# A change to a kernel

A Trainium2 kernel in raw Bass. Each change is traced through the code before it is run; then its result is given, and at the end why.

## The inputs

From the reference program:

~~~python
kernel_name = 'mk_adj_seq_d1_adj_r2_011d78'
_drawn_inputs = setup_inputs
def setup_inputs(seed: int=0):
    np.random.seed(seed)
    _w = jnp.asarray
    def _rec_inputs():
        import jax
        import jax.numpy as jnp
        _gk = jax.random.key(seed)
        x = -0.0005207 + 1.001 * jax.random.normal(jax.random.fold_in(_gk, 1), (8192, 128), jnp.float32)
        _a = jax.random.bernoulli(jax.random.fold_in(_gk, 2), 0.000488281, (8192, 8192))
        _a = jnp.logical_or(_a, jnp.swapaxes(_a, -1, -2))
        _a = jnp.logical_or(_a, jnp.eye(8192, dtype=bool))
        adj = _a.astype(jnp.int32)
        return (x, adj)
    x, adj = _rec_inputs()
    def _L0_gnn_setup():
        import jax, jax.numpy as jnp
        import numpy as np
        B, D = (4096, 128)
        EPS = 1e-05
        NEG_SLOPE = 0.2
        FILL_VAL = -1000000000.0
        def _layer_norm(x, gamma, beta):
            mu = jnp.mean(x, axis=-1, keepdims=True)
            var = jnp.mean(jnp.square(x - mu), axis=-1, keepdims=True)
            return (x - mu) * jax.lax.rsqrt(var + EPS) * gamma + beta
        key = jax.random.key(seed)
        ks = jax.random.split(key, 8)
        h = jax.random.normal(ks[0], (B, D), dtype=jnp.float32)
        adj = jax.random.randint(ks[1], (B, B), 0, 2, dtype=jnp.int32)
        W_w = jax.random.normal(ks[2], (D, D), dtype=jnp.float32) / np.sqrt(D)
        a1 = jax.random.normal(ks[3], (D,), dtype=jnp.float32) / np.sqrt(2 * D)
        a2 = jax.random.normal(ks[4], (D,), dtype=jnp.float32) / np.sqrt(2 * D)
        gamma = 1.0 + 0.02 * jax.random.normal(ks[5], (D,), dtype=jnp.float32)
        beta = 0.02 * jax.random.normal(ks[6], (D,), dtype=jnp.float32)
        return {'h': h, 'adj': adj, 'W_w': W_w, 'a1': a1, 'a2': a2, 'gamma': gamma, 'beta': beta}
    _L0_gnn_all = _L0_gnn_setup()
    _L0_gnn_in = {k: v for k, v in _L0_gnn_all.items() if k in ('W_w', 'a1', 'a2', 'gamma', 'beta')}
    del _L0_gnn_all
    return {'x': x, 'adj': adj, 'L0_gnn_W_w': _L0_gnn_in['W_w'], 'L0_gnn_a1': _L0_gnn_in['a1'], 'L0_gnn_a2': _L0_gnn_in['a2'], 'L0_gnn_gamma': _L0_gnn_in['gamma'], 'L0_gnn_beta': _L0_gnn_in['beta']}
def setup_inputs(seed=0):
    import zlib
    import numpy as np
    out = dict(_drawn_inputs(seed))
    spreads = {}
    factors = {}
    for name, (base, spread) in spreads.items():
        noise = np.random.default_rng([zlib.crc32(name.encode()), seed]).standard_normal(out[name].shape)
        drawn = base * np.exp(spread * noise) if base else spread * noise
        out[name] = jnp.asarray(drawn.astype(out[name].dtype))
    for name, factor in factors.items():
        out[name] = (out[name] * factor).astype(out[name].dtype)
    return out
~~~

## The kernel

This version passes the check below.

~~~python
from contextlib import ExitStack
from functools import partial
import concourse.bass as bass
from concourse import mybir
F32 = mybir.dt.float32
F32R = mybir.dt.float32r
BF16 = mybir.dt.bfloat16
I32 = mybir.dt.int32
U16 = mybir.dt.uint16
ALU = mybir.AluOpType
ACT = mybir.ActivationFunctionType
AX_X = mybir.AxisListType.X
RMAX = bass.bass_isa.ReduceOp.max
P = 128
N = 8192
D = 128
NB = N // P
SLOPE = 0.2
EPS = 1e-5
TINY = 1e-37
GB = 4
GI = GB * P
NG = N // GI
PAIR = 2
STEPS = NB // PAIR
CS = 4
CJ = CS * PAIR * P
BUFS = 4
BODY = CS * BUFS
BODIES = STEPS // BODY
SLOTS = 4
LOOK = SLOTS
DC = D + 2
TW = DC + D
DB = D + 1
CONV = 1
SPLIT = 256
XB = 8
XG = NB // XB
PER_BANK = 3
BANKS = (XB + PER_BANK - 1) // PER_BANK
PIECE = NB // 4
def gat_kernel(nc, x, adj, w, a1, a2, gamma, beta, out):
    ctx = ExitStack()
    with ctx:
        def sb(name, shape, dt=F32):
            return ctx.enter_context(nc.sbuf_tensor(name, shape, dt))
        def sem(name):
            return ctx.enter_context(nc.semaphore(name))
        adj_sb = sb("adj_sb", [P, BUFS, GB * CJ], I32)
        adj_bf = sb("adj_bf", [P, SLOTS, GB, PAIR * P], BF16)
        table = sb("table", [P, NB, TW], F32R)
        table_b = sb("table_b", [P, NB, DB], BF16)
        p_rows = sb("p_rows", [P, 2, GI])
        wgt = sb("wgt", [P, SLOTS, PAIR * GI])
        wgt_h = sb("wgt_h", [P, SLOTS, PAIR * GI], F32R)
        wgt_l = sb("wgt_l", [P, SLOTS, PAIR * GI], BF16)
        sums = sb("sums", [P, GB, TW])
        work = sb("work", [P, GB, D])
        x_res = sb("x_res", [P, GB, D])
        ident_bf = sb("ident_bf", [P, P], BF16)
        zeros = sb("zeros", [P, P], BF16)
        a_sb = sb("a_sb", [P, 2])
        gamma_sb = sb("gamma_sb", [P, D])
        beta_sb = sb("beta_sb", [P, D])
        top = sb("top", [P, 2])
        q_cols = sb("q_cols", [P, NB])
        g_cols = sb("g_cols", [P, NB])
        den = sb("den", [P, GB])
        rden = sb("rden", [P, GB])
        stats = sb("stats", [P, GB, 6])
        mean_sum = sb("mean_sum", [P, GB])
        mean_gap = sb("mean_gap", [P, GB])
        sq_sum = sb("sq_sum", [P, GB])
        var_eps = sb("var_eps", [P, GB])
        neg_mean = sb("neg_mean", [P, GB])
        rstd = sb("rstd", [P, GB])
        shift = sb("shift", [P, GB])
        minus_half = sb("minus_half", [P, GB])
        at_ps = ctx.enter_context(nc.psum_tensor("at_ps", [P, SLOTS, 512], F32))
        acc = ctx.enter_context(nc.psum_tensor("acc", [P, GB, 512], F32))
        p_dram = nc.dram_tensor("p_dram", [NB, P], F32, kind="Internal").ap()
        agg = sums[:, :, 0:D]
        spare = sums[:, :, :].rearrange("p b k -> p (b k)")
        w_sb, ident, p_t = spare[:, 0:D], spare[:, D:2 * D], spare[0:NB, 2 * D:2 * D + P]
        wt = spare[:, 3 * D:3 * D + DC]
        s_cols = spare[:, 4 * D + 2:4 * D + 2 + 2 * NB].rearrange("p (b o) -> p b o", o=2)
        gap = spare[:, 5 * D + 2:5 * D + 2 + NB]
        rise = spare[:, 5 * D + 2 + NB:5 * D + 2 + 2 * NB]
        p_cols = spare[:, 6 * D + 2:6 * D + 2 + NB]
        x_st = [wgt[:, u, :].rearrange("p (b k) -> p b k", b=XB) for u in range(2)]
        xt_sb = [wgt[:, 2 + u, :] for u in range(2)]
        xt_ps = [at_ps[:, 2 * u:2 * u + 2, :].rearrange("p a k -> p (a k)") for u in range(2)]
        misc = acc[:, BANKS, :]
        wh = adj_sb[:, 2:4, :].bitcast(F32).rearrange("p a (b k) -> p (a b) k", k=D)
        qh_all, ql_all = table[:, :, 0:D], table[:, :, DC:DC + D]
        w_loaded = sem("w_loaded")
        affine_loaded = sem("affine_loaded")
        x_loaded = [sem(f"x_loaded{u}") for u in range(2)]
        x_turned = sem("x_turned")
        xt_ready = sem("xt_ready")
        wh_ps = sem("wh_ps")
        wh_ready = sem("wh_ready")
        ident_zero = sem("ident_zero")
        consts_ready = sem("consts_ready")
        wt_ps = sem("wt_ps")
        wt_ready = sem("wt_ready")
        top_part = sem("top_part")
        top_ready = sem("top_ready")
        gap_ready = sem("gap_ready")
        factors_ready = sem("factors_ready")
        p_turned = sem("p_turned")
        p_t_ready = sem("p_t_ready")
        p_stored = sem("p_stored")
        p_loaded = sem("p_loaded")
        scaled = sem("scaled")
        qh_ready = sem("qh_ready")
        table_dve = sem("table_dve")
        table_pool = sem("table_pool")
        adj_loaded = [sem(f"adj_loaded{k}") for k in range(BUFS)]
        conv_act = sem("conv_act")
        conv_dve = sem("conv_dve")
        at_ready = sem("at_ready")
        e_ready = sem("e_ready")
        eh_ready = sem("eh_ready")
        el_dve = sem("el_dve")
        el_pool = sem("el_pool")
        used = sem("used")
        group_done = sem("group_done")
        acc_free = sem("acc_free")
        numer_ready = sem("numer_ready")
        den_ready = sem("den_ready")
        rden_ready = sem("rden_ready")
        agg_ready = sem("agg_ready")
        neg_ready = sem("neg_ready")
        elu_ready = sem("elu_ready")
        elu_sum = sem("elu_sum")
        x_res_loaded = sem("x_res_loaded")
        y_ready = sem("y_ready")
        stats_ready = sem("stats_ready")
        pair_ready = sem("pair_ready")
        moment_ready = sem("moment_ready")
        var_ready = sem("var_ready")
        rstd_ready = sem("rstd_ready")
        shift_ready = sem("shift_ready")
        norm_ready = sem("norm_ready")
        gamma_done = sem("gamma_done")
        out_ready = sem("out_ready")
        out_stored = sem("out_stored")
        def xacc_of(b):
            c = (b % PER_BANK) * DC
            return acc[:, b // PER_BANK, c:c + DC]
        def blocks_in(bank):
            return min(PER_BANK, XB - bank * PER_BANK)
        def rows_of(t, first, blocks):
            return t[bass.ds(first * P, blocks * P), :].rearrange("(b p) k -> p b k", p=P)
        def ahead_of(s):
            a = s + LOOK
            return (a // CS) % BUFS, a % CS, a // BODY
        def columns(t, buf, k, lo, hi):
            c = k * PAIR * P
            return t[:, buf, :].rearrange("p (b j) -> p b j", b=GB)[:, lo:hi, c:c + PAIR * P]
        block = ctx.enter_context(nc.Block())
        @block.sync
        def _(sp):
            def load_chunk(g, c, buf):
                src = adj[bass.ds(g * GI, GI), bass.ds(c * CJ, CJ)].rearrange("(b p) j -> p b j", p=P)
                sp.dma_start(adj_sb[:, buf, :].rearrange("p (b j) -> p b j", b=GB), src).then_inc(adj_loaded[buf], 16)
            def load_quad(g, quad):
                for k in range(BUFS):
                    sp.wait_ge(conv_act, g * STEPS + (quad * BUFS + k - BUFS + 1) * CS)
                    sp.wait_ge(conv_dve, g * STEPS + (quad * BUFS + k - BUFS + 1) * CS)
                    load_chunk(g, quad * BUFS + k, k)
            def load_p(g):
                row = p_dram[bass.ds(g * GB, GB), :].rearrange("(o b) p -> o (b p)", o=1)
                sp.dma_start(p_rows[:, bass.ds(g % 2, 1), :],
                             row.broadcast_to([P, GI])).then_inc(p_loaded, 16)
            def load_x(g):
                sp.wait_ge(y_ready, g * GB)
                sp.dma_start(x_res[:, :, :], rows_of(x, g * GB, GB)).then_inc(x_res_loaded, 16)
            def store(g):
                sp.wait_ge(out_ready, g * GB + GB)
                sp.dma_start(rows_of(out, g * GB, GB), work[:, :, :]).then_inc(out_stored, 16)
            sp.dma_start(w_sb[:, :], w).then_inc(w_loaded, 16)
            sp.dma_start(a_sb[:, 0:1], a1.rearrange("(k o) -> k o", o=1)).then_inc(w_loaded, 16)
            sp.dma_start(a_sb[:, 1:2], a2.rearrange("(k o) -> k o", o=1)).then_inc(w_loaded, 16)
            for u in range(2):
                sp.dma_start(x_st[u], rows_of(x, u * XB, XB)).then_inc(x_loaded[u], 16)
            with sp.Fori(1, XG // 2) as n:
                for u in range(2):
                    sp.wait_ge(x_turned, n * 2 + (u - 1))
                    sp.dma_start(x_st[u], rows_of(x, (n * 2 + u) * XB, XB)).then_inc(x_loaded[u], 16)
            sp.dma_start(gamma_sb[:, :], gamma.partition_broadcast(P)).then_inc(affine_loaded, 16)
            sp.dma_start(beta_sb[:, :], beta.partition_broadcast(P)).then_inc(affine_loaded, 16)
            load_chunk(0, 0, 0)
            load_chunk(0, 1, 1)
            sp.wait_ge(p_t_ready, 1)
            sp.dma_start(p_dram, p_t[:, :]).then_inc(p_stored, 16)
            sp.wait_ge(p_stored, 16)
            load_p(0)
            sp.wait_ge(table_dve, 5)
            sp.wait_ge(table_pool, 2)
            load_chunk(0, 2, 2)
            load_chunk(0, 3, 3)
            load_quad(0, 1)
            load_p(1)
            load_quad(1, 0)
            load_x(0)
            with sp.Fori(1, NG - 1) as g:
                load_quad(g, 1)
                sp.wait_ge(e_ready, g * STEPS)
                load_p(g + 1)
                load_quad(g + 1, 0)
                load_x(g)
                store(g - 1)
            load_quad(NG - 1, 1)
            load_x(NG - 1)
            store(NG - 2)
            store(NG - 1)
            sp.wait_ge(out_stored, 16 * NG + 16)
        @block.tensor
        def _(pe):
            def turn_tiles(slot):
                tile = at_ps[:, slot, :].bitcast(BF16)
                for k in range(PAIR):
                    for b in range(GB):
                        c = (k * GB + b) * P
                        mm = nc.tensor.transpose(tile[:, c:c + P], adj_bf[:, slot, b, k * P:(k + 1) * P], ident_bf[:, :])
                mm.then_inc(at_ready, 1)
            def multiply(step, j, slot):
                pe.wait_ge(eh_ready, step + 1)
                for k in range(PAIR):
                    row = table[:, bass.ds(j + k, 1), :].rearrange("p o k -> p (o k)")
                    for b in range(GB):
                        c = k * GI + b * P
                        nc.tensor.matmul(acc[:, b, 0:TW], wgt_h[:, slot, c:c + P], row,
                                         start=False, stop=False, skip_group_check=True)
                pe.wait_ge(el_dve, step + (SLOTS + 1))
                pe.wait_ge(el_pool, step + (SLOTS + 1))
                for k in range(PAIR):
                    row = table_b[:, bass.ds(j + k, 1), :].rearrange("p o k -> p (o k)")
                    for b in range(GB):
                        c = k * GI + b * P
                        mm = nc.tensor.matmul(acc[:, b, 0:DB], wgt_l[:, slot, c:c + P], row,
                                              start=False, stop=False, skip_group_check=True)
                mm.then_inc(used, 1)
            def turn_ahead(step, slot):
                pe.wait_ge(conv_act, step + (LOOK + 1))
                pe.wait_ge(conv_dve, step + (LOOK + 1))
                pe.wait_ge(e_ready, step + (LOOK - SLOTS + 1))
                turn_tiles(slot)
            def open_group(g):
                for b in range(GB):
                    pe.wait_ge(acc_free, g * GB + (b + 1))
                    nc.tensor.matmul(acc[:, b, 0:2], zeros[:, :], zeros[:, 0:2], start=True, stop=False,
                                     skip_group_check=True)
            def close_group():
                for b in range(GB):
                    mm = nc.tensor.matmul(acc[:, b, 0:2], zeros[:, :], zeros[:, 0:2], start=False, stop=True,
                                          skip_group_check=True)
                mm.then_inc(group_done, 1)
            def body_steps(g, body, ahead=BODY):
                for s in range(BODY):
                    step = g * STEPS + body * BODY + s
                    multiply(step, (body * BODY + s) * PAIR, s % SLOTS)
                    if s < ahead:
                        turn_ahead(step, s % SLOTS)
            pe.wait_ge(consts_ready, 4)
            pe.wait_ge(w_loaded, 16 * 3)
            nc.tensor.transpose(misc[:, 0:D], w_sb[:, :], ident[:, :])
            nc.tensor.matmul(misc[:, D:DC], w_sb[:, :], a_sb[:, :], start=True, stop=True).then_inc(wt_ps, 1)
            pe.wait_ge(wt_ready, 1)
            def turn_x(m, u, pair, first):
                pe.wait_ge(x_loaded[u], pair * 16 + 16)
                if not first:
                    pe.wait_ge(xt_ready, m - 1)
                for b in range(XB):
                    mm = nc.tensor.transpose(xt_ps[u][:, b * P:(b + 1) * P], x_st[u][:, b, :], ident[:, :])
                mm.then_inc(x_turned, 1)
            def project(m, u, first):
                pe.wait_ge(xt_ready, m + 1)
                if not first:
                    pe.wait_ge(wh_ready, m)
                for b in range(XB):
                    mm = nc.tensor.matmul(xacc_of(b), xt_sb[u][:, b * P:(b + 1) * P], wt[:, :], start=True, stop=True)
                mm.then_inc(wh_ps, 1)
            turn_x(0, 0, 0, True)
            turn_x(1, 1, 0, True)
            project(0, 0, True)
            project(1, 1, False)
            with pe.Fori(1, XG // 2) as n:
                turn_x(n * 2, 0, n, False)
                turn_x(n * 2 + 1, 1, n, False)
                project(n * 2, 0, False)
                project(n * 2 + 1, 1, False)
            pe.wait_ge(factors_ready, 3)
            nc.tensor.transpose(misc[0:NB, 0:P], p_cols[:, :], ident[:, :]).then_inc(p_turned, 1)
            for step in range(LOOK):
                if step == 0:
                    pe.wait_ge(xt_ready, XG)
                pe.wait_ge(conv_act, step + 1)
                pe.wait_ge(conv_dve, step + 1)
                turn_tiles(step)
            pe.wait_ge(table_dve, 5)
            pe.wait_ge(table_pool, 2)
            pe.wait_ge(wh_ready, XG)
            pe.wait_ge(p_t_ready, 1)
            with pe.Fori(0, NG - 1) as g:
                open_group(g)
                with pe.Fori(0, BODIES) as body:
                    body_steps(g, body)
                close_group()
            open_group(NG - 1)
            with pe.Fori(0, BODIES - 1) as body:
                body_steps(NG - 1, body)
            body_steps(NG - 1, BODIES - 1, BODY - LOOK)
            close_group()
        @block.scalar
        def _(act):
            def convert(step, buf, k, slot, first=False):
                if not first:
                    act.wait_ge(at_ready, step - (SLOTS - 1))
                nc.scalar.copy(adj_bf[:, slot, CONV:GB, :], columns(adj_sb, buf, k, CONV, GB)).then_inc(conv_act, 1)
            def convert_ahead(g, body, s):
                buf, k, use = ahead_of(s)
                if k == 0:
                    act.wait_ge(adj_loaded[buf], (g * BODIES + body) * 16 + (1 + use) * 16)
                convert(g * STEPS + body * BODY + (s + LOOK), buf, k, s % SLOTS)
            def high_part(step, slot):
                act.wait_ge(e_ready, step + 1)
                act.wait_ge(used, step + 1)
                nc.scalar.copy(wgt_h[:, slot, :], wgt[:, slot, :]).then_inc(eh_ready, 1)
            def take_sums(g):
                act.wait_ge(group_done, g + 1)
                for b in range(GB):
                    nc.scalar.copy(sums[:, b, :], acc[:, b, 0:TW]).then_inc(acc_free, 1)
            def divide(g, b):
                act.wait_ge(rden_ready, g + 1)
                act.wait_ge(numer_ready, g * GB + (b + 1))
                nc.scalar.activation(agg[:, b, :], agg[:, b, :], ACT.Copy, scale=rden[:, b:b + 1]).then_inc(agg_ready, 1)
            def negative(g):
                act.wait_ge(agg_ready, g * GB + GB)
                act.wait_ge(out_stored, g * 16 + 16)
                nc.scalar.activation(work[:, :, :], agg[:, :, :], ACT.Relu, scale=-1.0).then_inc(neg_ready, 1)
            def exponential(g):
                act.wait_ge(neg_ready, g + 1)
                nc.scalar.activation(work[:, :, :], work[:, :, :], ACT.Exp, scale=-1.0).then_inc(elu_ready, 1)
            def positive(g):
                nc.scalar.activation(agg[:, :, :], agg[:, :, :], ACT.Relu).then_inc(elu_ready, 1)
            def normalise(g, b):
                act.wait_ge(shift_ready, g + 1)
                nc.scalar.activation(work[:, b, :], agg[:, b, :], ACT.Identity, scale=rstd[:, b:b + 1],
                                     bias=shift[:, b:b + 1]).then_inc(norm_ready, 1)
            finals = {0: [take_sums], 9: [negative], 11: [exponential], 13: [positive]}
            for b in range(GB):
                finals[4 + b] = [partial(divide, b=b)]
                finals[25 + b] = [partial(normalise, b=b)]
            act.wait_ge(wt_ps, 1)
            nc.scalar.copy(wt[:, :], misc[:, 0:DC]).then_inc(wt_ready, 1)
            def copy_xt(m, u, first):
                act.wait_ge(x_turned, m + 1)
                if not first:
                    act.wait_ge(wh_ps, m - 1)
                nc.scalar.copy(xt_sb[u], xt_ps[u]).then_inc(xt_ready, 1)
            copy_xt(0, 0, True)
            copy_xt(1, 1, True)
            with act.Fori(1, XG // 2) as n:
                for u in range(2):
                    copy_xt(n * 2 + u, u, False)
            act.wait_ge(gap_ready, 2)
            nc.scalar.activation(p_cols[:, :], rise[:, :], ACT.Exp, scale=SLOPE - 1.0).then_inc(factors_ready, 1)
            nc.scalar.activation(q_cols[:, :], gap[:, :], ACT.Exp, scale=SLOPE).then_inc(factors_ready, 1)
            nc.scalar.activation(g_cols[:, :], gap[:, :], ACT.Exp, scale=1.0 - SLOPE).then_inc(factors_ready, 1)
            act.wait_ge(factors_ready, 2)
            nc.scalar.copy(table[:, :, D:D + 1], q_cols[:, :].rearrange("p (b o) -> p b o", o=1)).then_inc(qh_ready, 1)
            act.wait_ge(p_turned, 1)
            nc.scalar.copy(p_t[:, :], misc[0:NB, 0:P]).then_inc(p_t_ready, 1)
            for n in range(NB // PIECE):
                act.wait_ge(scaled, n + 1)
                nc.scalar.copy(qh_all[:, n * PIECE:(n + 1) * PIECE, :],
                               wh[:, n * PIECE:(n + 1) * PIECE, :]).then_inc(qh_ready, 1)
            def steps(g, body, last=None, ahead=BODY):
                for s in range(BODY):
                    if s < ahead:
                        convert_ahead(g, body, s)
                    high_part(g * STEPS + body * BODY + s, s % SLOTS)
                    if last is not None:
                        for final in finals.get(body * BODY + s, []):
                            final(last)
            act.wait_ge(adj_loaded[0], 16)
            for k in range(LOOK):
                convert(k, 0, k, k, first=True)
            with act.Fori(0, BODIES) as body:
                steps(0, body)
            with act.Fori(1, NG - 1) as g:
                for body in range(BODIES):
                    steps(g, body, g - 1)
            steps(NG - 1, 0, NG - 2)
            steps(NG - 1, BODIES - 1, NG - 2, ahead=BODY - LOOK)
            for s in sorted(finals):
                for final in finals[s]:
                    final(NG - 1)
        @block.vector
        def _(dve):
            def convert(step, buf, k, slot, first=False):
                if not first:
                    dve.wait_ge(at_ready, step - (SLOTS - 1))
                nc.vector.tensor_copy(adj_bf[:, slot, 0:CONV, :], columns(adj_sb, buf, k, 0, CONV)).then_inc(conv_dve, 1)
            def convert_ahead(g, body, s):
                buf, k, use = ahead_of(s)
                if k == 0:
                    dve.wait_ge(adj_loaded[buf], (g * BODIES + body) * 16 + (1 + use) * 16)
                convert(g * STEPS + body * BODY + (s + LOOK), buf, k, s % SLOTS)
            def weights(g, step, j, slot):
                dve.wait_ge(at_ready, step + 1)
                dve.wait_ge(el_dve, step + 1)
                dve.wait_ge(el_pool, step + 1)
                for k in range(PAIR):
                    ins = nc.vector.scalar_tensor_tensor(
                        out=wgt[:, slot, k * GI:(k + 1) * GI],
                        in0=p_rows[:, bass.ds(g % 2, 1), :].rearrange("p o i -> p (o i)"),
                        scalar=g_cols[:, bass.ds(j + k, 1)],
                        in1=at_ps[:, slot, :].bitcast(U16)[:, k * GI:(k + 1) * GI],
                        op0=ALU.max, op1=ALU.min)
                ins.then_inc(e_ready, 1)
            def low_part(step, slot):
                dve.wait_ge(eh_ready, step + 1)
                nc.vector.tensor_tensor(wgt_l[:, slot, 0:SPLIT], wgt[:, slot, 0:SPLIT],
                                        wgt_h[:, slot, 0:SPLIT].bitcast(F32), ALU.subtract).then_inc(el_dve, 1)
            def invert(g):
                dve.wait_ge(acc_free, g * GB + 2 * GB)
                nc.vector.scalar_tensor_tensor(out=den[:, :], in0=sums[:, :, D:D + 1].rearrange("p b o -> p (b o)"),
                                               scalar=TINY, in1=sums[:, :, D + 1:DC].rearrange("p b o -> p (b o)"),
                                               op0=ALU.max, op1=ALU.add).then_inc(den_ready, 1)
                dve.wait_ge(den_ready, g + 1)
                nc.vector.reciprocal(rden[:, :], den[:, :]).then_inc(rden_ready, 1)
            def numerator(g, b):
                nc.vector.tensor_tensor(agg[:, b, :], agg[:, b, :], sums[:, b, DC:TW], ALU.add).then_inc(numer_ready, 1)
            def join_elu(g, b):
                dve.wait_ge(elu_ready, g * 2 + 2)
                nc.vector.scalar_tensor_tensor(out=agg[:, b, :], in0=work[:, b, :], scalar=-1.0, in1=agg[:, b, :],
                                               op0=ALU.add, op1=ALU.add).then_inc(elu_sum, 1)
            def residual(g, b):
                dve.wait_ge(elu_sum, g * GB + (b + 1))
                dve.wait_ge(x_res_loaded, g * 16 + 16)
                nc.vector.tensor_tensor(agg[:, b, :], agg[:, b, :], x_res[:, b, :], ALU.add).then_inc(y_ready, 1)
            def statistics(g, b):
                dve.wait_ge(y_ready, g * GB + (b + 1))
                nc.vector.bn_stats(stats[:, b, :], agg[:, b, :]).then_inc(stats_ready, 1)
            def moments(g):
                def stat(k):
                    return stats[:, :, k:k + 1].rearrange("p b o -> p (b o)")
                dve.wait_ge(stats_ready, g * GB + GB)
                nc.vector.tensor_tensor(mean_sum[:, :], stat(1), stat(4), ALU.add).then_inc(pair_ready, 1)
                nc.vector.tensor_tensor(mean_gap[:, :], stat(1), stat(4), ALU.subtract).then_inc(pair_ready, 1)
                nc.vector.tensor_tensor(sq_sum[:, :], stat(2), stat(5), ALU.add).then_inc(pair_ready, 1)
            def moments_end(g):
                dve.wait_ge(pair_ready, g * 3 + 3)
                nc.vector.tensor_scalar(neg_mean[:, :], mean_sum[:, :], -0.5, None, ALU.mult).then_inc(moment_ready, 1)
                nc.vector.tensor_scalar(sq_sum[:, :], sq_sum[:, :], 1.0 / D, EPS, ALU.mult,
                                        ALU.add).then_inc(moment_ready, 1)
                nc.vector.tensor_tensor(mean_gap[:, :], mean_gap[:, :], mean_gap[:, :],
                                        ALU.mult).then_inc(moment_ready, 1)
                dve.wait_ge(moment_ready, g * 3 + 3)
                nc.vector.scalar_tensor_tensor(out=var_eps[:, :], in0=mean_gap[:, :], scalar=0.25, in1=sq_sum[:, :],
                                               op0=ALU.mult, op1=ALU.add).then_inc(var_ready, 1)
            finals = {s: [] for s in range(STEPS)}
            finals[2].append(invert)
            for b in range(GB):
                finals[3 + b].append(partial(numerator, b=b))
                finals[14 + b].append(partial(join_elu, b=b))
                finals[15 + b].append(partial(residual, b=b))
                finals[19 + b].append(partial(statistics, b=b))
            finals[23].append(moments)
            finals[24].append(moments_end)
            def take_wh(m):
                dve.wait_ge(wh_ps, m + 1)
                for r in range(BANKS):
                    k = blocks_in(r)
                    src = acc[:, r, 0:k * DC].rearrange("p (b k) -> p b k", k=DC)
                    nc.vector.tensor_copy(wh[:, bass.ds(m * XB + r * PER_BANK, k), :], src[:, :, 0:D])
                    last = nc.vector.tensor_copy(s_cols[:, bass.ds(m * XB + r * PER_BANK, k), :], src[:, :, D:DC])
                last.then_inc(wh_ready, 1)
            with dve.Fori(0, XG) as m:
                take_wh(m)
            dve.wait_ge(wh_ready, XG)
            s_j = s_cols[:, :, 1:2].rearrange("p b o -> p (b o)")
            s_i = s_cols[:, :, 0:1].rearrange("p b o -> p (b o)")
            nc.vector.reduce_max(top[:, 0:1], s_j, AX_X).then_inc(top_part, 1)
            dve.wait_ge(top_ready, 1)
            nc.vector.tensor_scalar(rise[:, :], s_i, top[:, 1:2], 0.0, ALU.add, ALU.max).then_inc(gap_ready, 1)
            nc.vector.tensor_scalar(gap[:, :], s_j, top[:, 1:2], None, ALU.subtract).then_inc(gap_ready, 1)
            dve.wait_ge(factors_ready, 2)
            for n in range(NB // PIECE):
                lo, hi = n * PIECE, (n + 1) * PIECE
                q_wide = q_cols[:, lo:hi].rearrange("p (b o) -> p b o", o=1).broadcast_to([P, PIECE, D])
                nc.vector.tensor_tensor(wh[:, lo:hi, :], wh[:, lo:hi, :], q_wide, ALU.mult).then_inc(scaled, 1)
            dve.wait_ge(qh_ready, 1)
            nc.vector.tensor_tensor(table[:, :, D + 1:DC], q_cols[:, :].rearrange("p (b o) -> p b o", o=1),
                                    table[:, :, D:D + 1].bitcast(F32), ALU.subtract).then_inc(table_dve, 1)
            nc.vector.tensor_copy(table_b[:, :, D:DB], q_cols[:, :].rearrange("p (b o) -> p b o", o=1)).then_inc(table_dve, 1)
            dve.wait_ge(scaled, NB // PIECE)
            nc.vector.tensor_copy(table_b[:, :, 0:D], wh).then_inc(table_dve, 1)
            for n in range(2):
                dve.wait_ge(qh_ready, n + 2)
                nc.vector.tensor_tensor(ql_all[:, n * PIECE:(n + 1) * PIECE, :], wh[:, n * PIECE:(n + 1) * PIECE, :],
                                        qh_all[:, n * PIECE:(n + 1) * PIECE, :].bitcast(F32),
                                        ALU.subtract).then_inc(table_dve, 1)
            def steps(g, body, first=0, last=None, ahead=BODY):
                for s in range(first, BODY):
                    step = g * STEPS + body * BODY + s
                    if last is not None and body == 0 and s == 0:
                        dve.wait_ge(p_loaded, g * 16 + 16)
                    if s < ahead:
                        convert_ahead(g, body, s)
                    weights(g, step, (body * BODY + s) * PAIR, s % SLOTS)
                    low_part(step - 1, (s - 1) % SLOTS)
                    if last is not None:
                        for final in finals.get(body * BODY + s, []):
                            final(last)
            dve.wait_ge(adj_loaded[0], 16)
            for k in range(LOOK):
                convert(k, 0, k, k, first=True)
            dve.wait_ge(factors_ready, 3)
            dve.wait_ge(p_loaded, 16)
            convert_ahead(0, 0, 0)
            weights(0, 0, 0, 0)
            steps(0, 0, first=1)
            with dve.Fori(1, BODIES) as body:
                steps(0, body)
            with dve.Fori(1, NG - 1) as g:
                for body in range(BODIES):
                    steps(g, body, last=g - 1)
            steps(NG - 1, 0, last=NG - 2)
            steps(NG - 1, BODIES - 1, last=NG - 2, ahead=BODY - LOOK)
            low_part(NG * STEPS - 1, (NG * STEPS - 1) % SLOTS)
            for s in sorted(finals):
                for final in finals[s]:
                    final(NG - 1)
        @block.gpsimd
        def _(pool):
            def low_part(step, slot):
                pool.wait_ge(eh_ready, step + 1)
                nc.gpsimd.tensor_tensor(wgt_l[:, slot, SPLIT:PAIR * GI], wgt[:, slot, SPLIT:PAIR * GI],
                                        wgt_h[:, slot, SPLIT:PAIR * GI].bitcast(F32), ALU.subtract).then_inc(el_pool, 1)
            def deviation(g):
                pool.wait_ge(var_ready, g + 1)
                nc.gpsimd.tensor_tensor(rstd[:, :], var_eps[:, :], minus_half[:, :], ALU.pow).then_inc(rstd_ready, 1)
                pool.wait_ge(rstd_ready, g + 1)
                nc.gpsimd.tensor_tensor(shift[:, :], neg_mean[:, :], rstd[:, :], ALU.mult).then_inc(shift_ready, 1)
            def times_gamma(g, b):
                pool.wait_ge(norm_ready, g * GB + (b + 1))
                nc.gpsimd.tensor_tensor(work[:, b, :], work[:, b, :], gamma_sb[:, :], ALU.mult).then_inc(gamma_done, 1)
            def plus_beta(g, b):
                pool.wait_ge(gamma_done, g * GB + (b + 1))
                nc.gpsimd.tensor_tensor(work[:, b, :], work[:, b, :], beta_sb[:, :], ALU.add).then_inc(out_ready, 1)
            finals = {s: [] for s in range(STEPS)}
            finals[24].append(deviation)
            for b in range(GB):
                finals[26 + b].append(partial(times_gamma, b=b))
                finals[28 + b].append(partial(plus_beta, b=b))
            nc.gpsimd.memset(ident[:, :], 0.0).then_inc(ident_zero, 1)
            pool.wait_ge(ident_zero, 1)
            nc.gpsimd.affine_select(out=ident[:, :], in_=ident[:, :], compare_op=ALU.not_equal, fill=1.0, base=0,
                                    pattern=[[-1, P]], channel_multiplier=1).then_inc(consts_ready, 1)
            pool.wait_ge(consts_ready, 1)
            nc.gpsimd.tensor_copy(ident_bf[:, :], ident[:, :]).then_inc(consts_ready, 1)
            nc.gpsimd.memset(zeros[:, :], 0.0).then_inc(consts_ready, 1)
            nc.gpsimd.memset(minus_half[:, :], -0.5).then_inc(consts_ready, 1)
            pool.sem_inc(el_dve, SLOTS)
            pool.sem_inc(el_pool, SLOTS)
            pool.sem_inc(used, SLOTS)
            pool.sem_inc(acc_free, GB)
            pool.sem_inc(out_stored, 16)
            pool.wait_ge(top_part, 1)
            nc.gpsimd.partition_all_reduce(top[:, 1:2], top[:, 0:1], P, RMAX).then_inc(top_ready, 1)
            for n in range(2, 4):
                pool.wait_ge(qh_ready, n + 2)
                nc.gpsimd.tensor_tensor(ql_all[:, n * PIECE:(n + 1) * PIECE, :], wh[:, n * PIECE:(n + 1) * PIECE, :],
                                        qh_all[:, n * PIECE:(n + 1) * PIECE, :].bitcast(F32),
                                        ALU.subtract).then_inc(table_pool, 1)
            def steps(g, body, last=None):
                for s in range(BODY):
                    low_part(g * STEPS + body * BODY + s, s % SLOTS)
                    if last is not None:
                        for final in finals.get(body * BODY + s, []):
                            final(last)
            pool.wait_ge(affine_loaded, 16 * 2)
            with pool.Fori(0, BODIES) as body:
                steps(0, body)
            with pool.Fori(1, NG) as g:
                for body in range(BODIES):
                    steps(g, body, last=g - 1)
            for s in sorted(finals):
                for final in finals[s]:
                    final(NG - 1)
_INS = ["x", "adj", "L0_gnn_W_w", "L0_gnn_a1", "L0_gnn_a2", "L0_gnn_gamma", "L0_gnn_beta"]
_OUT = ((N, D), "float32")
def kernel(**inputs):
    import numpy as _np
    import concourse.bacc as _bacc
    from concourse import mybir as _mybir
    from concourse.bass_utils import run_bass_kernel_spmd as _run
    nc = _bacc.Bacc("TRN2", target_bir_lowering=False, num_devices=1)
    arrays, args = {}, []
    for name in _INS:
        a = _np.ascontiguousarray(inputs[name])
        arrays[f"in_{name}"] = a
        args.append(nc.dram_tensor(f"in_{name}", a.shape, _mybir.dt.from_np(a.dtype), kind="ExternalInput").ap())
    shape, dtype = _OUT
    out = nc.dram_tensor("out", shape, _mybir.dt.from_np(_np.dtype(dtype)), kind="ExternalOutput").ap()
    gat_kernel(nc, *args, out)
    return _run(nc, [arrays], core_ids=[0]).results[0]["out"]
~~~

## The check

Each version is built for the chip and then run in the instruction-level simulator with its race detector on. The run must end, and the outputs must be finite and agree with the reference within bounds. A version can fail by a data race, a semaphore race, a deadlock, NaN or inf, wrong values, a read of memory that it has not written, or a refusal by the build. The simulator fills memory that was never written with NaN and refuses most reads of bytes that still belong to an earlier tile.

## Change 1, to the kernel above

~~~diff
--- before.py
+++ after.py
@@ -33,7 +33,9 @@
 DC = D + 2
 TW = DC + D
 DB = D + 1
-CONV = 1
+TWO = 2
+LEAD = 5
+CONV = 64
 SPLIT = 256
 XB = 8
 XG = NB // XB
@@ -48,7 +50,7 @@
         def sem(name):
             return ctx.enter_context(nc.semaphore(name))
         adj_sb = sb("adj_sb", [P, BUFS, GB * CJ], I32)
-        adj_bf = sb("adj_bf", [P, SLOTS, GB, PAIR * P], BF16)
+        adj_bf = sb("adj_bf", [P, SLOTS // TWO, GB, TWO * PAIR * P], BF16)
         table = sb("table", [P, NB, TW], F32R)
         table_b = sb("table_b", [P, NB, DB], BF16)
         p_rows = sb("p_rows", [P, 2, GI])
@@ -155,11 +157,13 @@
         def rows_of(t, first, blocks):
             return t[bass.ds(first * P, blocks * P), :].rearrange("(b p) k -> p b k", p=P)
         def ahead_of(s):
-            a = s + LOOK
+            a = s + LEAD
             return (a // CS) % BUFS, a % CS, a // BODY
-        def columns(t, buf, k, lo, hi):
+        def slots_of(a):
+            return adj_bf[:, (a // TWO) % (SLOTS // TWO), :, :]
+        def columns(buf, k):
             c = k * PAIR * P
-            return t[:, buf, :].rearrange("p (b j) -> p b j", b=GB)[:, lo:hi, c:c + PAIR * P]
+            return adj_sb[:, buf, :].rearrange("p (b j) -> p b j", b=GB)[:, :, c:c + TWO * PAIR * P]
         block = ctx.enter_context(nc.Block())
         @block.sync
         def _(sp):
@@ -168,8 +172,8 @@
                 sp.dma_start(adj_sb[:, buf, :].rearrange("p (b j) -> p b j", b=GB), src).then_inc(adj_loaded[buf], 16)
             def load_quad(g, quad):
                 for k in range(BUFS):
-                    sp.wait_ge(conv_act, g * STEPS + (quad * BUFS + k - BUFS + 1) * CS)
-                    sp.wait_ge(conv_dve, g * STEPS + (quad * BUFS + k - BUFS + 1) * CS)
+                    sp.wait_ge(conv_act, g * (STEPS // TWO) + (quad * BUFS + k - BUFS + 1) * (CS // TWO))
+                    sp.wait_ge(conv_dve, g * (STEPS // TWO) + (quad * BUFS + k - BUFS + 1) * (CS // TWO))
                     load_chunk(g, quad * BUFS + k, k)
             def load_p(g):
                 row = p_dram[bass.ds(g * GB, GB), :].rearrange("(o b) p -> o (b p)", o=1)
@@ -220,12 +224,13 @@
             sp.wait_ge(out_stored, 16 * NG + 16)
         @block.tensor
         def _(pe):
-            def turn_tiles(slot):
-                tile = at_ps[:, slot, :].bitcast(BF16)
+            def turn_tiles(a):
+                tile = at_ps[:, a % SLOTS, :].bitcast(BF16)
                 for k in range(PAIR):
                     for b in range(GB):
                         c = (k * GB + b) * P
-                        mm = nc.tensor.transpose(tile[:, c:c + P], adj_bf[:, slot, b, k * P:(k + 1) * P], ident_bf[:, :])
+                        j = (a % TWO * PAIR + k) * P
+                        mm = nc.tensor.transpose(tile[:, c:c + P], slots_of(a)[:, b, j:j + P], ident_bf[:, :])
                 mm.then_inc(at_ready, 1)
             def multiply(step, j, slot):
                 pe.wait_ge(eh_ready, step + 1)
@@ -244,11 +249,14 @@
                         mm = nc.tensor.matmul(acc[:, b, 0:DB], wgt_l[:, slot, c:c + P], row,
                                               start=False, stop=False, skip_group_check=True)
                 mm.then_inc(used, 1)
-            def turn_ahead(step, slot):
-                pe.wait_ge(conv_act, step + (LOOK + 1))
-                pe.wait_ge(conv_dve, step + (LOOK + 1))
-                pe.wait_ge(e_ready, step + (LOOK - SLOTS + 1))
-                turn_tiles(slot)
+            def turn_ahead(g, body, s):
+                a = s + LOOK
+                if a % TWO == 0:
+                    twos = g * (STEPS // TWO) + body * (BODY // TWO)
+                    pe.wait_ge(conv_act, twos + (a // TWO + 1))
+                    pe.wait_ge(conv_dve, twos + (a // TWO + 1))
+                pe.wait_ge(e_ready, g * STEPS + body * BODY + (a - SLOTS + 1))
+                turn_tiles(a)
             def open_group(g):
                 for b in range(GB):
                     pe.wait_ge(acc_free, g * GB + (b + 1))
@@ -264,7 +272,7 @@
                     step = g * STEPS + body * BODY + s
                     multiply(step, (body * BODY + s) * PAIR, s % SLOTS)
                     if s < ahead:
-                        turn_ahead(step, s % SLOTS)
+                        turn_ahead(g, body, s)
             pe.wait_ge(consts_ready, 4)
             pe.wait_ge(w_loaded, 16 * 3)
             nc.tensor.transpose(misc[:, 0:D], w_sb[:, :], ident[:, :])
@@ -298,8 +306,8 @@
             for step in range(LOOK):
                 if step == 0:
                     pe.wait_ge(xt_ready, XG)
-                pe.wait_ge(conv_act, step + 1)
-                pe.wait_ge(conv_dve, step + 1)
+                pe.wait_ge(conv_act, step // TWO + 1)
+                pe.wait_ge(conv_dve, step // TWO + 1)
                 turn_tiles(step)
             pe.wait_ge(table_dve, 5)
             pe.wait_ge(table_pool, 2)
@@ -317,15 +325,20 @@
             close_group()
         @block.scalar
         def _(act):
-            def convert(step, buf, k, slot, first=False):
-                if not first:
-                    act.wait_ge(at_ready, step - (SLOTS - 1))
-                nc.scalar.copy(adj_bf[:, slot, CONV:GB, :], columns(adj_sb, buf, k, CONV, GB)).then_inc(conv_act, 1)
+            def convert(step, buf, k, a):
+                if step is not None:
+                    act.wait_ge(at_ready, step + (TWO - SLOTS))
+                nc.scalar.copy(slots_of(a)[:, :, CONV:TWO * PAIR * P], columns(buf, k)[:, :, CONV:TWO * PAIR * P]).then_inc(conv_act, 1)
             def convert_ahead(g, body, s):
                 buf, k, use = ahead_of(s)
                 if k == 0:
                     act.wait_ge(adj_loaded[buf], (g * BODIES + body) * 16 + (1 + use) * 16)
-                convert(g * STEPS + body * BODY + (s + LOOK), buf, k, s % SLOTS)
+                convert(g * STEPS + body * BODY + (s + LEAD), buf, k, s + LEAD)
+            def convert_first():
+                for a in range(0, LEAD, TWO):
+                    if a % CS == 0:
+                        act.wait_ge(adj_loaded[a // CS], 16)
+                    convert(None if a < SLOTS else a, a // CS, a % CS, a)
             def high_part(step, slot):
                 act.wait_ge(e_ready, step + 1)
                 act.wait_ge(used, step + 1)
@@ -381,36 +394,39 @@
                                wh[:, n * PIECE:(n + 1) * PIECE, :]).then_inc(qh_ready, 1)
             def steps(g, body, last=None, ahead=BODY):
                 for s in range(BODY):
-                    if s < ahead:
+                    if (s + LEAD) % TWO == 0 and s < ahead:
                         convert_ahead(g, body, s)
                     high_part(g * STEPS + body * BODY + s, s % SLOTS)
                     if last is not None:
                         for final in finals.get(body * BODY + s, []):
                             final(last)
-            act.wait_ge(adj_loaded[0], 16)
-            for k in range(LOOK):
-                convert(k, 0, k, k, first=True)
+            convert_first()
             with act.Fori(0, BODIES) as body:
                 steps(0, body)
             with act.Fori(1, NG - 1) as g:
                 for body in range(BODIES):
                     steps(g, body, g - 1)
             steps(NG - 1, 0, NG - 2)
-            steps(NG - 1, BODIES - 1, NG - 2, ahead=BODY - LOOK)
+            steps(NG - 1, BODIES - 1, NG - 2, ahead=BODY - LEAD)
             for s in sorted(finals):
                 for final in finals[s]:
                     final(NG - 1)
         @block.vector
         def _(dve):
-            def convert(step, buf, k, slot, first=False):
-                if not first:
-                    dve.wait_ge(at_ready, step - (SLOTS - 1))
-                nc.vector.tensor_copy(adj_bf[:, slot, 0:CONV, :], columns(adj_sb, buf, k, 0, CONV)).then_inc(conv_dve, 1)
+            def convert(step, buf, k, a):
+                if step is not None:
+                    dve.wait_ge(at_ready, step + (TWO - SLOTS))
+                nc.vector.tensor_copy(slots_of(a)[:, :, 0:CONV], columns(buf, k)[:, :, 0:CONV]).then_inc(conv_dve, 1)
             def convert_ahead(g, body, s):
                 buf, k, use = ahead_of(s)
                 if k == 0:
                     dve.wait_ge(adj_loaded[buf], (g * BODIES + body) * 16 + (1 + use) * 16)
-                convert(g * STEPS + body * BODY + (s + LOOK), buf, k, s % SLOTS)
+                convert(g * STEPS + body * BODY + (s + LEAD), buf, k, s + LEAD)
+            def convert_first():
+                for a in range(0, LEAD, TWO):
+                    if a % CS == 0:
+                        dve.wait_ge(adj_loaded[a // CS], 16)
+                    convert(None if a < SLOTS else a, a // CS, a % CS, a)
             def weights(g, step, j, slot):
                 dve.wait_ge(at_ready, step + 1)
                 dve.wait_ge(el_dve, step + 1)
@@ -511,19 +527,16 @@
                     step = g * STEPS + body * BODY + s
                     if last is not None and body == 0 and s == 0:
                         dve.wait_ge(p_loaded, g * 16 + 16)
-                    if s < ahead:
+                    if (s + LEAD) % TWO == 0 and s < ahead:
                         convert_ahead(g, body, s)
                     weights(g, step, (body * BODY + s) * PAIR, s % SLOTS)
                     low_part(step - 1, (s - 1) % SLOTS)
                     if last is not None:
                         for final in finals.get(body * BODY + s, []):
                             final(last)
-            dve.wait_ge(adj_loaded[0], 16)
-            for k in range(LOOK):
-                convert(k, 0, k, k, first=True)
+            convert_first()
             dve.wait_ge(factors_ready, 3)
             dve.wait_ge(p_loaded, 16)
-            convert_ahead(0, 0, 0)
             weights(0, 0, 0, 0)
             steps(0, 0, first=1)
             with dve.Fori(1, BODIES) as body:
@@ -532,7 +545,7 @@
                 for body in range(BODIES):
                     steps(g, body, last=g - 1)
             steps(NG - 1, 0, last=NG - 2)
-            steps(NG - 1, BODIES - 1, last=NG - 2, ahead=BODY - LOOK)
+            steps(NG - 1, BODIES - 1, last=NG - 2, ahead=BODY - LEAD)
             low_part(NG * STEPS - 1, (NG * STEPS - 1) % SLOTS)
             for s in sorted(finals):
                 for final in finals[s]:
~~~

### Trace

1. The diff in order.
- Constants: TWO=2, LEAD=5, CONV=64, now a column split instead of a block split.
- `adj_bf` becomes [P, 2, 4, 512] bf16 instead of [P, 4, 4, 256].
- `ahead_of` uses LEAD. `slots_of` and a 512-wide `columns` are new.
- `load_quad` waits on `conv_act`/`conv_dve` are rescaled by TWO.
- PE: `turn_tiles(a)`, `turn_ahead(g, body, s)` and the opening turns change.
- ACT and DVE: `convert`, `convert_ahead` and `convert_first` change, along with the odd-s condition and `ahead=BODY - LEAD`. DVE loses `convert_ahead(0, 0, 0)`.

2. Sizes: STEPS=32, BODY=16, BODIES=2, NG=16, CS=4, CJ=1024. `adj_bf` holds 4096 elements per partition before and after, so space is unchanged. For `columns(buf, k)`, k is `a % 4` with a even, so k is 0 or 2. The windows are 0:512 and 512:1024, inside each block's 1024 columns.

3. Is every pair converted exactly once? `convert_first` takes a=0, 2, 4. In a body, `(s + LEAD) % TWO == 0` selects s=1,3,...,15, giving a=6,8,...,20. The next body's s=1 gives its a=6, which is 22 in the first body's count, so no gap opens. In the last body `s < 11` leaves s=1..9 and a=6..14, ending on the pair of steps 14 and 15. DVE starts with `steps(0, 0, first=1)`, and s=0 is even, so dropping `convert_ahead(0, 0, 0)` loses nothing. The total is 256 pairs for 512 steps.

4. Do the tiles hold the right columns? Step a should read chunk columns (a%4)*256 + k*128. For a=5, the pair a=4 loaded window 0:512 of chunk 1. `j = (a % TWO * PAIR + k) * P` gives 256 and 384, which is correct. For a=7, the pair a=6 loaded 512:1024 and j=256 reaches 768, also correct. The slot half is `(a // TWO) % 2` on every engine. Body length 16 is a multiple of 4, so using a local a is consistent with the global one.

5. Are all bytes written before a transpose? DVE writes `[:, :, 0:CONV]`, columns 0:64 of all four blocks; ACT writes 64:512. They are disjoint and together complete. Tile columns 0:128 straddle both writers, so PE must wait for both. At a even it waits on `conv_act` and `conv_dve` >= twos + a/2 + 1. For a=4 that is 3, the count after `convert_first`. For a=6 it is 4, from s=1. For a=16 it is 9. In the last body twos=248 and a=14 gives 256, exactly the final count. The odd a has no wait of its own, but the preceding turn on PE already waited for its pair. The opening turns wait 1,1,2,2, which also match.

6. Can a convert overwrite a half still being read? Pair A reuses the half of A-4 and A-3. `wait_ge(at_ready, step + (TWO - SLOTS))` demands A-2 completed turns, covering tiles 0 to A-3. A=4 waits 2 and A=6 waits 4. The increment is attached to the last transpose, and the Trainium skill's PSUM page says matmuls complete in program order. The half is therefore free, and earlier writes to it are ordered through PE's own waits.

7. Could `adj_sb` be overwritten early? For g=0, quad=1, k=0 the wait is (4-3)*2=2: both pairs of chunk 0. At k=3 it is 8, pairs through steps 14 and 15. For g=1, quad=0, k=0 it is 16-6=10, covering steps 16 to 19, the previous occupant of buffer 0. Both engines are waited for. This closes the WAR.

8. Load waits: a=8, 12, 16, 20 have k==0. In the first body these give buffers 2, 3 at 16 and buffers 0, 1 at 32, since `use` is 0, 0, 1, 1. `convert_first` waits on buffer 0 at a=0 and buffer 1 at a=4. Pairs with k=2 share the chunk already waited for. A second load of a buffer cannot be in flight with the first, because it needs converts that follow the first load's wait. Thus no mixed DMA increments can satisfy these thresholds. Buffers 2 and 3 overlap `wh`, but `convert_first` touches only 0 and 1, and loads 2 and 3 still follow `table_dve` 5 and `table_pool` 2.

9. Does the stronger `at_ready` wait create a cycle at startup? Both converters finish a=0 and a=2 before waiting for 2 turns at a=4. PE needs only one convert from each for its first two turns, and those turns precede its table waits. The cycle is absent.

10. In steady state, at odd s the convert waits for s+3 turns. Four opening turns plus turns after multiplies mean it needs `turn_ahead(s-2)`. That multiply needs `high_part(s-2)`, `low_part(s-2)` on DVE, done in iteration s-1, and the Pool low part. Its tile a=s+2 belongs to pair s+1, converted at s-4. For s=1 the four opening turns suffice. At s=15 it needs turn 13, whose pair 16 was converted at s=11. All are earlier in each queue.

11. At a group boundary, s=1 needs the turn made at step 31 of the old group, before `close_group` and `open_group`. ACT iteration 0 has no convert, runs `high_part(0)` and then `take_sums`. `group_done` needs `low_part` of the old step 31, which DVE issues in iteration 0. At s=3 PE must finish multiply(1). `open_group` is freed by ACT at iteration 0, and DVE issues `low_part(1)` in iteration 2 before `invert`, which waits only on `acc_free`. No ring.

12. Finals and loads under the new lead: DVE and ACT at s=25 need multiply(23), whose Pool low part precedes `deviation` at 24. Pool's gamma work waits on ACT 25 onwards, before the Pool parts needed at s=31, namely 29. Chunk (g+1, 0) is needed at s=27; its load needs conv 16g+10, reached at s=13. The following buffer 1 is needed at s=31 and its load opens after s=17. Chunk (g+1, 4), needed at s=11 of the next group, follows `store(g - 1)`, satisfied after Pool step 31. SP cannot be stuck behind it, since step 31 needs only chunks already issued.

13. Operands: ACT copies int32 [128, 4, 448] to bf16, and DVE copies [128, 4, 64]; both are SBUF with partitions in dim 0. PE reads contiguous [128, 128] bf16 slices. `at_ps` slots and their `e_ready` wait remain at s+1, so PE writes a bank only after DVE has read it. Adjacency values 0 and 1 are exact in bf16.

14. No fault emerged. The riskiest new access is the paired overwrite of `adj_bf`, closed by `wait_ge(at_ready, step + (TWO - SLOTS))`; the rescaled conversion counts close the chunk reloads. The forecast is a pass, with the remaining doubt mainly in an overlooked wait cycle.

Verdict before the run: it passes the check (chance of passing: 91 in 100).

### Result

The version passed the check.

## Why change 1 passed

A near version failed with a data race:

~~~text
RaceCondition: Single-core race (core 0)
WRITE(adj_bf) without proper synchronization with prior op WRITE(adj_bf) which is DVE instruction #63, but this WRITE is only synchronized with DVE instructions through #62.
Prior Instruction I-3106 : DVE TensorCopy wait:S[at_ready]>=2 out=[dt.bfloat16@adj_bf_set:[[4096, 128], [512, 4], [1, 64]]] in=[dt.int32@adj_sb_set+4096:[[16384, 128], [1024, 4], [1, 64]]]  update:S[conv_dve]++1
Current Instruction I-3110 : DVE TensorCopy wait:S[at_ready]>=3 out=[dt.bfloat16@adj_bf_set:[[4096, 128], [512, 4], [1, 64]]] in=[dt.int32@adj_sb_set+4352:[[16384, 128], [1024, 4], [1, 64]]]  update:S[conv_dve]++1
~~~

From that version to this one:

~~~diff
--- before.py
+++ after.py
@@ -538,5 +538,4 @@
             dve.wait_ge(factors_ready, 3)
             dve.wait_ge(p_loaded, 16)
-            convert_ahead(0, 0, 0)
             weights(0, 0, 0, 0)
             steps(0, 0, first=1)
~~~

The easiest place to break is the reuse of an `adj_bf` half. `slots_of(a)` returns half `(a // TWO) % (SLOTS // TWO)`, so a=4 and a=5 name the same half. Converting on even a only keeps successive converts in alternate halves. Before pair A overwrites the half of A-4, `wait_ge(at_ready, step + (TWO - SLOTS))` demands A-2 turns. The last one covers tile A-3, which PE turned only after `conv_act` and `conv_dve` reported that pair. The earlier write is therefore ordered too.

The near version kept `convert_ahead(0, 0, 0)` on DVE. There a=5, so `buf, k` is 1, 1: source 4096+256=4352 and wait 5-2=3, exactly I-3110. I-3106 is the convert of a=4 (source 4096, wait 2) into the same half. Three turns cover tiles 0 to 2 and say nothing about the a=4 write, DVE instruction #63, so the second write was not ordered after it.

The rule comes from the message: program order on DVE does not order two overlapping writes; a wait or an explicit drain must cover the first one's completion. In the kernel before the change the same call was sound: step 4 was its proper step, in another slot than the convert before it. The extra call would also add one to `conv_dve`, letting PE's waits pass a pair early; not run.

On a chip. No chip run of this version is shown, and a pass in the simulator leaves that open.

The trace in hindsight. The forecast was right. Steps 3 and 6 decided it: each pair is converted once, and the reused half is ordered through `at_ready` and PE's own waits, earlier writes included. Recounted: 256 pairs, final wait 248+8=256, `load_quad` thresholds 2, 8 and 10, s+3 turns needed at odd s. No conclusion is false, but step 11 says that `invert` waits only on `acc_free`; it also waits on `den_ready`, which DVE's own preceding instruction raises, so no ring follows. Step 3 says that dropping the call "loses nothing"; it did not go on to see that keeping it would put a second write into the half just written. The pass settles the wait-cycle doubt of step 14 in the simulator.

To carry over. When a convert is widened to fill a slot for two steps, check that every leftover single-step call is gone, prologue included: one odd-step call writes the half just written, behind a wait that covers only older readers.
